# Recurrent context attention, mixture of experts, conditioned cross-attention and feed-forward block

A Trainium2 kernel in raw Bass, and a series of changes to it. Each change is traced through the code, then its result is given.

Five engine programs run in one block and are ordered only by semaphores; a `Tally` turns repeated self-waits into counts of `base + n`. Setup groups on PE fill PSUM bank `g % 8` with transposes or small matmuls, and ACT (odd groups) and DVE (even groups) evacuate them. The middle is a software pipeline over `CH` = 4 chunks: stage k interleaves the recurrent steps of chunk k with the expert units of chunk k - 1. A unit goes from PE matmuls to a `Tanh` on ACT, the `gu` product on DVE and the `hid` product on Pool, and then to `down` on PE, which accumulates in `bank(5)`. Attention over 16 batch pairs and a feed-forward loop over 4 chunks follow, and the sync engine stores each finished chunk.

## The inputs

The reference program's inputs, by name, type and shape:

~~~text
x: float32 [32, 64, 128]
cond_1024: float32 [32, 128]
ctx_1024: float32 [32, 64, 128]
L0_xcond_W_attn: float32 [64, 256]
L0_xcond_b_attn: float32 [64]
L0_xcond_W_comb: float32 [128, 256]
L0_xcond_b_comb: float32 [128]
L0_xcond_W_ih: float32 [128, 128]
L0_xcond_b_ih: float32 [128]
L0_xcond_W_hh: float32 [128, 128]
L0_xcond_b_hh: float32 [128]
L0_xcond_W_out: float32 [128, 128]
L0_xcond_b_out: float32 [128]
L0_ffn_router_w: float32 [64, 128]
L0_ffn_e_bias: float32 [64]
L0_ffn_Wg: float32 [64, 128, 64]
L0_ffn_Wu: float32 [64, 128, 64]
L0_ffn_Wd: float32 [64, 64, 128]
L0_ffn_SWg: float32 [128, 128]
L0_ffn_SWu: float32 [128, 128]
L0_ffn_SWd: float32 [128, 128]
L1_xcond_attn1_wq: float32 [128, 1024]
L1_xcond_attn1_wk: float32 [128, 1024]
L1_xcond_attn1_wv: float32 [128, 1024]
L1_xcond_attn1_wo: float32 [1024, 128]
L1_xcond_attn1_bo: float32 [128]
L1_xcond_attn2_wq: float32 [128, 1024]
L1_xcond_attn2_wk: float32 [128, 1024]
L1_xcond_attn2_wv: float32 [128, 1024]
L1_xcond_attn2_wo: float32 [1024, 128]
L1_xcond_attn2_bo: float32 [128]
L1_xcond_ff_w1: float32 [128, 1024]
L1_xcond_ff_b1: float32 [1024]
L1_xcond_ff_w2: float32 [512, 128]
L1_xcond_ff_b2: float32 [128]
L1_xcond_norm1_w: float32 [128, 256]
L1_xcond_norm1_b: float32 [256]
L1_xcond_norm2_w: float32 [128, 256]
L1_xcond_norm2_b: float32 [256]
L1_xcond_norm3_w: float32 [128, 256]
L1_xcond_norm3_b: float32 [256]
L1_ffn_weight: float32 [128, 128]
L1_ffn_disha: float32 [64, 128]
~~~

## The kernel

This version passes the check below. Parts that the changes do not touch are left out, as marked.

~~~python
from contextlib import ExitStack
import concourse.bass as bass
from concourse import mybir
F32 = mybir.dt.float32
F16 = mybir.dt.float16
ALU = mybir.AluOpType
ACT = mybir.ActivationFunctionType
AX_X = mybir.AxisListType.X
P = 128
EPS = 1e-5
SPLIT = 4097.0
TAKEN = -3.0e38
IDLE_GAPS = 4
class Tally:
    def __init__(self, engine, sem, per):
        self.engine, self.sem, self.per = engine, sem, per
        self.base, self.n = 0, 0
    def round(self, k):
        assert self.n in (0, self.per), (self.n, self.per)
        self.base, self.n = k * self.per, 0
    def end(self):
        assert self.n == self.per, (self.n, self.per)
    def mark(self, ins):
        ins.then_inc(self.sem, 1)
        self.n += 1
    def settle(self, ins):
        self.mark(ins)
        self.engine.wait_ge(self.sem, self.base + self.n)
def build(nc, ins, out):
    B, T, D = ins["x"].shape
    L = ins["ctx_1024"].shape[1]
    E, _, I = ins["L0_ffn_Wg"].shape
    TL = P // B
    NT = T // TL
    CH = 4
    TPC = NT // CH
    SPC = T // CH
    CT = SPC * B
    PAIRS = E // 2
    NPAIR = B // 2
    G = 8
    GE = E // G
    TOPG = 4
    DH = 64
    H = ins["L1_xcond_attn1_wq"].shape[1] // DH
    HP = H // 2
    FC = ins["L1_xcond_ff_w2"].shape[0] // P
    assert D == P and L == 64 and I == 64 and CT == 512 and H == 16 and TPC == 4
    ctx = ExitStack()
    with ctx:
        def sb(name, shape, dt=F32):
            return ctx.enter_context(nc.sbuf_tensor(name, shape, dt))
        def sem(name):
            return ctx.enter_context(nc.semaphore(name))
# ... lines 55 to 89 left out
        M = [sb(f"M{a}", [P, H, P]) for a in range(2)]
# ... lines 91 to 170 left out
        PT = wu_f[:, 2048:3072].rearrange("p (b r d) -> p b r d", b=2, d=P)
        OT = wu_f[:, 3072:4096].rearrange("p (h b q) -> p h b q", b=2, q=64)
        ps = ctx.enter_context(nc.psum_tensor("ps", [P, 8, 512], F32))
# ... lines 174 to 186 left out
        def apart(eng):
            eng.sem_inc(s["waited_apart"], 1)
        def bank(i):
            return ps[:, i, :]
        groups = []
        def tr(in_):
            return ("t", in_)
        groups.append(("rnn_w_in", [(0, tr(raw_attn[:, 0:D])), (L, tr(raw_attn[:, 0:D])),
                                    (2 * L, tr(raw_attn[:, D:])), (3 * L, tr(raw_attn[:, D:]))],
                       w_attnT[:, :, :].rearrange("p a b -> p (a b)"), None))
        groups.append(("rnn_w_in", [(0, tr(raw_comb[:, 0:D])), (P, tr(raw_comb[:, D:])), (2 * P, tr(raw_ih[:, :])),
                                    (3 * P, tr(raw_hh[:, :]))], w_T[:, :, :].rearrange("p a b -> p (a b)"), None))
        groups.append(("rnn_w_in", [(0, tr(raw_out[:, :])), (P, tr(raw_ffn[:, :])), (2 * P, tr(raw_cond[:, :])),
                                    (2 * P + B, tr(raw_router[:, :]))], w_T2[:, :], None))
        for g in range(4):
            groups.append(("ctx_in", [(i * P, tr(ctx_tok[:, 4 * g + i, :])) for i in range(4)],
                           ctxT[:, g * 512:(g + 1) * 512], None))
        for g in range(4):
            groups.append(("none", [(i * P, ("m", ctxT[:, (4 * g + i) * P:(4 * g + i + 1) * P], w_T[:, 1, :]))
                                    for i in range(4)],
                           encC[:, 4 * g:4 * g + 4, :].rearrange("p a b -> p (a b)"), 3 + g))
        for g in range(4):
            groups.append(("xn_ready", [(i * P, tr(xn[:, 4 * g + i, :])) for i in range(4)],
                           xnT[:, g * 512:(g + 1) * 512], None))
        N_RNN = len(groups)
        for w in range(4):
            for g in range(2):
                groups.append(("qk_in", [(i * P, tr(raw_qk[:, w, (4 * g + i) * P:(4 * g + i + 1) * P]))
                                            for i in range(4)],
                               big[:, w, 4 * g:4 * g + 4, :].rearrange("p a b -> p (a b)"), None))
        for a in range(2):
            for g in range(4):
                heads = range(8 * (g // 2) + g % 2, 8 * (g // 2) + 8, 2)
                groups.append(("none", [((h % 8 // 2) * P, ("m", big[64 * (h % 2):64 * (h % 2) + 64, 2 * a, h // 2, :],
                                                       big[64 * (h % 2):64 * (h % 2) + 64, 2 * a + 1, h // 2, :]))
                                        for h in heads],
                               M[a][:, heads[0]:heads[-1] + 1:2, :], N_RNN + 8 - 1))
        n_norm = len(groups)
        groups.append(("norm_in", [(j * B, ("m", norm_w[:, j // 2, (j % 2) * P:(j % 2 + 1) * P], condT))
                                   for j in range(6)], ss[:, :, :].rearrange("p a b -> p (a b)"), 2))
        N_SETUP = len(groups)
        def evacuated(eng, g):
            eng.wait_ge(s["setup_act"] if g % 2 else s["setup_dve"], g // 2 + 1)
        def width(items):
            last, what = items[-1]
            n = what[1].shape[0] if what[0] == "t" else what[2].shape[-1]
            return last + n
        def evac(eng, copy, g, post=None):
            need, items, dst, _ = groups[g]
            eng.wait_ge(s["setup_ps"], g + 1)
            src = bank(g % 8)[:, 0:width(items)]
            if len(dst.shape) == 3:
                src = src.rearrange("p (a b) -> p a b", b=P)
            copy(dst, src).then_inc(s["setup_act"] if g % 2 else s["setup_dve"], 1)
        GAPS = IDLE_GAPS * SPC
        PRO = {0: 0, 1: 1, 3: 2, 5: 3, 7: 4, 9: 5, 12: 6}
        UNITS = PAIRS + 1
        U0, U1 = 13, 60
        unit_gap = [U0 + (n * (U1 - U0)) // (UNITS - 1) for n in range(UNITS)]
        units_at = {g: [n for n in range(UNITS) if unit_gap[n] == g] for g in range(GAPS + 4)}
        block = ctx.enter_context(nc.Block())
        @block.sync
        def _(sp):
            xv = ins["x"].rearrange("b (n t) d -> t b n d", t=TL)
            for tl in range(TL):
                sp.dma_start(xtok[tl * B:(tl + 1) * B, :, :], xv[tl]).then_inc(s["x_in"], 16)
            for a in range(2):
                sp.dma_start(ctx_tok[a * L:(a + 1) * L, :, :],
                             ins["ctx_1024"].rearrange("(j a) l d -> a l j d", a=2)[a]).then_inc(s["ctx_in"], 16)
            for a in range(2):
                for j, w in enumerate(("wq", "wk")):
                    sp.dma_start(raw_qk[:, 2 * a + j, :], ins[f"L1_xcond_attn{a + 1}_{w}"]).then_inc(s["qk_in"], 16)
            sp.dma_start(wg[:, :, :], ins["L0_ffn_Wg"].rearrange("e h i -> h e i")).then_inc(s["moe_w_in"], 16)
            for sbuf, name in ((swg, "L0_ffn_SWg"), (swu, "L0_ffn_SWu"), (swd, "L0_ffn_SWd")):
                sp.dma_start(sbuf[:, :], ins[name]).then_inc(s["moe_w_in"], 16)
            evacuated(sp, N_SETUP - 1)
            evacuated(sp, N_SETUP - 2)
            sp.dma_start(wu[:, :, :], ins["L0_ffn_Wu"].rearrange("e h i -> h e i")).then_inc(s["moe_w_in"], 16)
            for a in range(2):
                sp.dma_start(wd[a * I:(a + 1) * I, :, :],
                             ins["L0_ffn_Wd"].rearrange("(n a) i h -> a i n h", a=2)[a]).then_inc(s["moe_w_in"], 16)
            for a in range(2):
                sp.dma_start(wv[a][:, :], ins[f"L1_xcond_attn{a + 1}_wv"]).then_inc(s["att_w_in"], 16)
                for half in range(2):
                    view = ins[f"L1_xcond_attn{a + 1}_wo"].rearrange("(r A s d) n -> A s d r n", A=2, s=2, d=DH)
                    for t in range(2):
                        sp.dma_start(wo[a][half * DH:(half + 1) * DH, t::2, :], view[half, t])\
                          .then_inc(s["att_w_in"], 16)
                sp.dma_start(bo_row[a][:, :], ins[f"L1_xcond_attn{a + 1}_bo"].unsqueeze(0)).then_inc(s["att_w_in"], 16)
            sp.dma_start(w1[:, :], ins["L1_xcond_ff_w1"]).then_inc(s["att_w_in"], 16)
            sp.dma_start(w2[:, :, :], ins["L1_xcond_ff_w2"].rearrange("(c p) n -> p c n", p=P)).then_inc(s["att_w_in"], 16)
            sp.dma_start(b1c[:, :], ins["L1_xcond_ff_b1"].rearrange("(c p) -> p c", p=P),
                         allow_slow_non_contiguous=True).then_inc(s["att_w_in"], 16)
            sp.dma_start(b2_row[:, :], ins["L1_xcond_ff_b2"].unsqueeze(0)).then_inc(s["att_w_in"], 16)
            outv = out.rearrange("b t d -> (b t) d").rearrange("(n p) d -> p n d", p=P)
            with sp.Fori(0, CH) as j:
                sp.wait_ge(s["f_out"], j + 1)
                sp.dma_start(outv[:, bass.ts(j, TPC), :], x2tok[:, bass.ts(j, TPC), :]).then_inc(s["out_stored"], 16)
            sp.wait_ge(s["out_stored"], 16 * CH)
        ATT_DMAS = 2 * (1 + 4 + 1) + 4
        RNN_DMAS = 16
        MOE_DMAS = 7
        NORM_DMAS = 6
        @block.gpsimd
        def _(pool):
            chain = [0]
            def settle(ins_):
                chain[0] += 1
                ins_.then_inc(s["pool_chain"], 1)
                pool.wait_ge(s["pool_chain"], chain[0])
            for m in (ident, ident16):
                settle(nc.gpsimd.memset(m[:, :], 0.0))
                settle(nc.gpsimd.affine_select(out=m[:, :], in_=m[:, :], compare_op=ALU.not_equal, fill=1.0, base=0,
                                               pattern=[[-1, P]], channel_multiplier=1))
            settle(nc.gpsimd.memset(tri[:, :, :], 1.0))
            settle(nc.gpsimd.affine_select(out=tri[:, :, :], in_=tri[:, :, :], compare_op=ALU.is_gt, fill=0.0, base=0,
                                           pattern=[[1, G], [-1, G]], channel_multiplier=0))
            for i, v in enumerate((SPLIT, -0.5, 0.5, EPS)):
                settle(nc.gpsimd.memset(consts[:, i:i + 1], v))
            settle(nc.gpsimd.memset(carry[:, :], 0.0))
            settle(nc.gpsimd.memset(same[:, :], 0.0))
            for tl in range(TL):
                r = slice(tl * B, (tl + 1) * B)
                for t2 in range(TL):
                    settle(nc.gpsimd.tensor_copy(same[r, t2 * B:(t2 + 1) * B], ident[r, r]))
            settle(nc.gpsimd.memset(upto[:, :], 0.0))
            for tl in range(TL):
                r = slice(tl * B, (tl + 1) * B)
                for t2 in range(tl, TL):
                    settle(nc.gpsimd.tensor_copy(upto[r, t2 * B:(t2 + 1) * B], ident[r, r]))
            ev = ebmask[:, :].rearrange("p (j a) -> p j a", a=2)
            for half in range(2):
                for a in range(2):
                    settle(nc.gpsimd.memset(ev[half * 64:(half + 1) * 64, :, a], 1.0 if a == half else 0.0))
            settle(nc.gpsimd.memset(blockmask[:, :], 1.0))
            settle(nc.gpsimd.memset(blockmask[:, :].rearrange("p (n k) -> p n k", k=32)[:, :, 0:1], 0.0))
            nc.gpsimd.memset(ones_row[:, :], 1.0).then_inc(s["consts_ready"], 2)
            pool.wait_ge(s["den0_ready"], 1)
            half_b = k_half.broadcast_to([P, NT])
            nc.gpsimd.tensor_tensor(den, var, half_b, ALU.pow).then_inc(s["den0_ready"], 1)
            def pool_chunk(k, c):
                c0 = c * TPC
                def tok(t):
                    return t[:, bass.ds(c0, TPC), :]
                def col(v):
                    return v[:, bass.ds(c0, TPC)].unsqueeze(2).broadcast_to([P, TPC, P])
                qh, ql, p, w, t, u, e = (ex[:, i, :].rearrange("p (n d) -> p n d", d=P) for i in range(7))
                q = tok(xn)
                split_b = k_split.unsqueeze(2).broadcast_to([P, TPC, P])
                add, sub, mul = ALU.add, ALU.subtract, ALU.mult
                for o, a, b, op in ((t, q, split_b, mul), (u, t, q, sub), (qh, t, u, sub), (ql, q, qh, sub),
                                    (p, q, col(den), mul), (t, qh, col(den_hi), mul), (t, t, p, sub),
                                    (w, qh, col(den_lo), mul), (t, t, w, add), (w, ql, col(den_hi), mul),
                                    (t, t, w, add), (w, ql, col(den_lo), mul), (t, t, w, add),
                                    (e, tok(cen), p, sub), (e, e, t, sub), (e, e, col(rden), mul)):
                    k.settle(nc.gpsimd.tensor_tensor(o, a, b, op))
                    apart(pool)
                k.mark(nc.gpsimd.tensor_tensor(tok(cen), q, e, add))
            pool.wait_ge(s["xn_ready"], 1)
            ex_t = Tally(pool, s["exact_ready"], 17)
            with pool.Fori(0, CH) as c:
                ex_t.round(c)
                pool_chunk(ex_t, c)
                ex_t.end()
            pool.wait_ge(s["exact_ready"], CH * 17)
            pool.wait_ge(s["setup_ps"], N_RNN)
            settle(nc.gpsimd.memset(pick, 0.0))
            for half in range(2):
                view = pick[half * E:(half + 1) * E].rearrange("p n (a i) -> p n a i", a=2)
                nc.gpsimd.affine_select(out=view, in_=view, compare_op=ALU.not_equal, fill=1.0, base=0,
                                        pattern=[[-2, PAIRS], [-1, 2], [0, I]], channel_multiplier=1)\
                  .then_inc(s["pick_ready"], 1)
            pool.wait_ge(s["pick_ready"], 2)
            def stage(m):
                t = Tally(pool, s["rstd_ready"], 2)
                t.round(m)
                pool.wait_ge(s["stats_ready"], m + 1)
                t.settle(nc.gpsimd.tensor_tensor(rstd[:, :], mv[:, :, 1], k_eps.broadcast_to([P, TPC]), ALU.add))
                t.mark(nc.gpsimd.tensor_tensor(rstd[:, :], rstd[:, :], k_rsqrt.broadcast_to([P, TPC]), ALU.pow))
                for n in range(UNITS):
                    done = m * UNITS + n
                    pool.wait_ge(s["gu_ready"], done + 1)
                    if n < PAIRS:
                        pool.wait_ge(s["cb_ready"], m * PAIRS + n + 1)
                    if n >= 2:
                        pool.wait_ge(s["y_ready"], done - 1)
                    other = cbs[:, n % 2, :] if n < PAIRS else k_half.broadcast_to([P, CT])
                    nc.gpsimd.tensor_tensor(hid[:, n % 2, :], gu[:, n % 2, :], other, ALU.mult)\
                      .then_inc(s["hid_ready"], 1)
            stage(0)
            with pool.Fori(1, CH) as m:
                stage(m)
            pool.wait_ge(s["y_ready"], CH * UNITS)
            nc.gpsimd.memset(Vbd[:, :, :, :], 0.0).then_inc(s["vbd_zero"], 1)
            with pool.Fori(0, NPAIR) as i:
                t = Tally(pool, s["a_pool"], 3)
                t.round(i)
                for n in range(3):
                    pool.wait_ge(s["a_stats"], i * 3 + n + 1)
                    t.settle(nc.gpsimd.tensor_tensor(arstd[:, :], amv[:, 1:2], k_eps, ALU.add))
                    nc.gpsimd.tensor_tensor(arstd[:, :], arstd[:, :], k_rsqrt, ALU.pow).then_inc(s["a_rstd"], 1)
                    if n > 0:
                        for b in range(2):
# ... lines 390 to 402 left out
        def _(act):
# ... lines 404 to 423 left out
            def setup(g):
                evac(act, copy, g)
            for g in range(1, N_SETUP, 2):
                setup(g)
            def rnn_exp(t):
                act.wait_ge(s["nmax_ready"], t + 1)
                nc.scalar.activation(e_sb[:, :], bank(6)[0:B, 0:2 * L], ACT.Exp, bias=nmax[:, :],
                                     accum_out=esum[:, :]).then_inc(s["exp_ready"], 1)
            def rnn_tanh(t, st):
                act.wait_ge(s["hn_ready"], t + 1)
                nc.scalar.activation(Hc[:, st, :], bank(7)[:, 64:64 + B], ACT.Tanh, bias=bh[:, :])\
                  .then_inc(s["h_ready"], 1)
            def xn_chunk(k):
                if not isinstance(k, int):
                    act.wait_ge(s["hn_ready"], k * SPC)
                nc.scalar.copy(xnc[:, :], xnT[:, bass.ds(k * CT, CT)]).then_inc(s["xnc_ready"], 1)
            def part(m, p):
                if p == 3:
                    act.wait_ge(s["tr_ready"], 2 * m + 1)
                    nc.scalar.copy(xT[:, :, bass.ds(m * SPC, SPC)].rearrange("p b t -> p t b"),
                                   bank(1).rearrange("p (t b) -> p t b", b=B)).then_inc(s["x1T_ready"], 1)
                elif p == 4:
                    act.wait_ge(s["router_ps"], m + 1)
                    nc.scalar.activation(ez[:, :, :], bank(0)[:, 0:TPC * E].rearrange("p (n e) -> p n e", e=E),
                                         ACT.Exp, scale=-1.0).then_inc(s["ez_ready"], 1)
                elif p == 6:
                    act.wait_ge(s["coefT_ps"], m + 1)
                    nc.scalar.copy(coefT[:, :], bank(4)[:, 0:256].bitcast(F16)).then_inc(s["coefT_ready"], 1)
            def unit(m, n):
                done = m * UNITS + n
                act.wait_ge(s["gu_ps"], done + 1)
                if n >= 2:
                    act.wait_ge(s["gu_ready"], done - 1)
                nc.scalar.activation(th[:, n % 2, :], bank(n % 2), ACT.Tanh, scale=0.5).then_inc(s["th_ready"], 1)
                if n < PAIRS:
                    act.wait_ge(s["cb_ps"], m * PAIRS + n + 1)
                    if n >= 2:
                        act.wait_ge(s["hid_ready"], done - 1)
                    nc.scalar.copy(cbs[:, n % 2, :], bank(4)).then_inc(s["cb_ready"], 1)
            def stage(k, rnn, moe):
                if rnn:
                    xn_chunk(k)
                for gap in range(GAPS):
                    st, place = divmod(gap, IDLE_GAPS)
                    if rnn:
                        if place == 0:
                            rnn_exp(k * SPC + st)
                        elif place == 3:
                            rnn_tanh(k * SPC + st, st)
                    if moe:
                        if gap in PRO:
                            part(k - 1, PRO[gap])
                        for n in units_at[gap]:
                            unit(k - 1, n)
            evacuated(act, 2)
            nc.scalar.copy(Hc[:, SPC - 1, :], condT).then_inc(s["h_ready"], 1)
            evacuated(act, N_RNN - 1)
            evacuated(act, N_RNN - 2)
# ... lines 482 to 485 left out
            with act.Fori(0, NPAIR) as i:
                act.wait_ge(s["x2_ready"], CH)
                nc.scalar.copy(x2s[:, :], xT[:, :, :].rearrange("p b t -> p (b t)")[:, bass.ts(i, P)]).then_inc(s["a_slices"], 1)
                nc.scalar.copy(ctxs[:, :], ctxT[:, bass.ts(i, P)]).then_inc(s["a_slices"], 1)
                act.wait_ge(s["vbd_zero"], 1)
                for a in range(2):
# ... lines 492 to 497 left out
                    for b in range(2):
                        for A in range(2):
                            src = ps[64 * b:64 * b + 64, 6:8, :].rearrange("p k (r a x) -> p (k r) a x", a=2, x=2 * DH)
                            nc.scalar.copy(
                                Vbd[64 * A:64 * A + 64, b, :, 64 * A:64 * A + 64].rearrange("p (r t) x -> p r t x", t=2),
                                src[:, :, A, :].rearrange("p r (t x) -> p r t x", t=2)).then_inc(s["a_V"], 1)
                    for b in range(2):
                        act.wait_ge(s["a_sub"], q * 2 + b + 1)
                        nc.scalar.activation(Pm[:, b, :, :], Pm[:, b, :, :], ACT.Exp, scale=1.0 / DH ** 0.5)\
                          .then_inc(s["a_exp"], 1)
                    for b in range(2):
                        act.wait_ge(s["a_PTps"], q * 2 + b + 1)
                        nc.scalar.copy(PT[:, b, :, :], bank(4 + b).rearrange("p (r x) -> p r x", x=P)).then_inc(s["a_PT"], 1)
            with act.Fori(0, CH) as j:
                for c in range(FC):
# ... lines 513 to 515 left out
                act.wait_ge(s["f_nT2"], j + 1)
                nc.scalar.copy(xn2T[:, :], bank(5)).then_inc(s["f_n2"], 1)
        @block.vector
        def _(dve):
            V = nc.vector
            chain = [0]
            def settle(ins_):
                chain[0] += 1
                ins_.then_inc(s["dve_setup"], 1)
                dve.wait_ge(s["dve_setup"], chain[0])
# ... lines 526 to 553 left out
            def split(hi, lo, a, t, u):
                settle(V.tensor_scalar(t, a, SPLIT, None, mul))
                settle(V.tensor_tensor(u, t, a, sub))
                settle(V.tensor_tensor(hi, t, u, sub))
                settle(V.tensor_tensor(lo, a, hi, sub))
# ... lines 559 to 577 left out
            def setup(g):
                evac(dve, V.tensor_copy, g)
# ... lines 580 to 604 left out
            def part(m, p):
# ... lines 606 to 618 left out
                elif p == 2:
                    dve.wait_ge(s["cnt_ready"], m + 1)
                    pt.settle(V.tensor_scalar(keep[:, :], bank(2)[:, 0:TPC], 0.0, None, ALU.is_equal))
                    dve.wait_ge(s["wout_ps"], m + 1)
                    dve.wait_ge(s["exact_ready"], CH * 17)
                    for t in range(TPC):
                        pt.mark(V.scalar_tensor_tensor(x1c[:, t, :], bank(0)[:, t * P:(t + 1) * P], keep[:, t:t + 1],
# ... lines 626 to 681 left out
                                                     score[:, :, :].rearrange("p n e -> p (n e)"), ALU.is_lt, mul))
                    pt.settle(V.tensor_reduce(csum[:, :], coef[:, :, :], AX_X, add))
                    pt.settle(V.tensor_scalar(csum[:, :], csum[:, :], 1e-20, None, add))
                    pt.settle(V.reciprocal(csum[:, :], csum[:, :]))
                    pt.settle(V.tensor_scalar(csum[:, :], csum[:, :], 2.5 * 0.5, None, mul))
                    pt.settle(V.tensor_tensor(coef[:, :, :], coef[:, :, :],
                                              csum[:, :].unsqueeze(2).broadcast_to([P, TPC, E]), mul))
                    pt.settle(V.tensor_copy(coef2[:, :, 0, :], coef[:, :, :]))
                    V.tensor_tensor(coef2[:, :, 1, :], coef[:, :, :], coef2[:, :, 0, :], sub).then_inc(s["coef_ready"], 1)
            def unit(m, n):
                done = m * UNITS + n
                dve.wait_ge(s["th_ready"], done + 1)
                if n > 0:
                    dve.wait_ge(s["gu_ready"], done)
                ut.settle(V.scalar_tensor_tensor(ga[:, :], th[:, n % 2, :], 1.0, bank(n % 2), add, mul))
                if n >= 2:
                    dve.wait_ge(s["hid_ready"], done - 1)
                V.tensor_tensor(gu[:, n % 2, :], ga[:, :], bank(2 + n % 2), mul).then_inc(s["gu_ready"], 1)
            def stage(k, rnn_on, moe):
                if rnn_on:
                    rt.round(k)
                if moe:
                    pt.round(k - 1)
                    ut.round(k - 1)
                for gap in range(GAPS + 1):
                    st, place = divmod(gap, IDLE_GAPS)
                    if rnn_on and gap < GAPS:
                        rnn(k * SPC + st, place)
                    if moe:
                        if gap in PRO:
                            part(k - 1, PRO[gap])
                        for n in units_at.get(gap - 1, []):
                            unit(k - 1, n)
                if moe:
                    m = k - 1
                    dve.wait_ge(s["gu_ready"], (m + 1) * UNITS)
                    dve.wait_ge(s["y_ready"], (m + 1) * UNITS)
                    dst = xT[:, :, bass.ds(m * SPC, SPC)].rearrange("p b t -> p t b")
                    dve.wait_ge(s["x1T_ready"], m + 1)
                    V.tensor_tensor(dst, dst, bank(5).rearrange("p (t b) -> p t b", b=B), add)\
                     .then_inc(s["x2_ready"], 1)
            stage(0, True, False)
            with dve.Fori(1, CH) as k:
                stage(k, True, True)
            stage(CH, False, True)
            evacuated(dve, n_norm)
            for j in range(6):
                last = V.tensor_scalar(ss[:, j, :], ss[:, j, :], norm_b[:, j:j + 1], 1.0 if j % 2 == 0 else 0.0, add, add)
                settle(last)
            at = Tally(dve, s["a_dve"], 15)
            with dve.Fori(0, NPAIR) as i:
                at.round(i)
                dve.wait_ge(s["a_x2T"], i + 1)
                x2ps = bank(0)[:, 0:P]
                x2 = x2tok[:, bass.ds(i, 1), :].rearrange("p n d -> p (n d)")
                at.settle(V.tensor_copy(x2, x2ps))
                def stats_of(x, n):
                    at.settle(V.bn_stats(ast[:, :], x))
                    apart(dve)
                    V.bn_aggr(amv[:, :], ast[:, :]).then_inc(s["a_stats"], 1)
                    dve.wait_ge(s["a_rstd"], i * 3 + n + 1)
                stats_of(x2ps, 0)
                at.settle(V.tensor_scalar(xin[:, :], x2ps, amv[:, 0:1], arstd[:, :], sub, mul))
                a2 = a2tok[:, bass.ds(i, 1), :].rearrange("p n d -> p (n d)")
                for a, (res, new) in enumerate(((xin[:, :], r1[:, :]), (r1[:, :], a2))):
# ... lines 747 to 758 left out
                    for b in range(2):
                        dve.wait_ge(s["a_Sps"], q * 2 + b + 1)
                        S = bank(2 + b).rearrange("p (h k) -> p h k", k=64)
                        at.settle(V.tensor_reduce(amax[:, b, :], S, AX_X, ALU.max))
                        V.tensor_tensor(Pm[:, b, :, :], S, amax[:, b, :].unsqueeze(2).broadcast_to([P, HP, 64]), sub)\
                         .then_inc(s["a_sub"], 1)
                    for b in range(2):
                        dve.wait_ge(s["a_exp"], q * 2 + b + 1)
                        at.settle(V.tensor_reduce(asum[:, b, :], Pm[:, b, :, :], AX_X, add))
                        V.reciprocal(asum[:, b, :], asum[:, b, :]).then_inc(s["a_rsum"], 1)
                    for b in range(2):
                        dve.wait_ge(s["a_Ops"], q * 2 + b + 1)
                        V.tensor_copy(OT[:, :, b, :], bank(6 + b).rearrange("p (h x) -> p h x", x=64)).then_inc(s["a_O"], 1)
                    dve.wait_ge(s["a_Wps"], q + 1)
                    last = V.tensor_tensor(new, bank(1)[:, 128:256], res, add)
                    if a == 0:
                        at.settle(last)
                    else:
                        at.mark(last)
                dve.wait_ge(s["a_dve"], at.base + at.n)
                at.end()
            ft = Tally(dve, s["f_dve"], 18)
            with dve.Fori(0, CH) as j:
                ft.round(j)
                a2 = a2tok[:, bass.ts(j, TPC), :]
                x2 = x2tok[:, bass.ts(j, TPC), :]
                def norm4(n, src):
                    for t in range(TPC):
                        ft.mark(V.bn_stats(stats[:, t, :], src[:, t, :]))
                    dve.wait_ge(s["f_dve"], ft.base + ft.n)
                    apart(dve)
                    for t in range(TPC):
                        last = V.bn_aggr(mv[:, t, :], stats[:, t, :])
                        if t < TPC - 1:
                            ft.mark(last)
                    last.then_inc(s["f_stats"], 1)
                    dve.wait_ge(s["f_rstd"], j * 2 + n + 1)
                    for t in range(TPC):
                        V.tensor_scalar(xn2c[:, t, :], src[:, t, :], mv[:, t, 0:1], rstd[:, t:t + 1], sub, mul)\
                         .then_inc(s["f_norm"], 1)
                ft.settle(V.tensor_copy(x1c[:, :, :], a2))
                norm4(0, x1c)
                dve.wait_ge(s["f_nT"], j + 1)
                v8 = bank(0).rearrange("p (b t) -> p b t", t=T)
                h8 = xn2T[:, :].rearrange("p (b t) -> p b t", t=T)
                ft.settle(V.tensor_tensor(h8, v8, ss[:, 4, bass.ds(j * 8, 8)].unsqueeze(2).broadcast_to([P, 8, T]), mul))
                V.tensor_tensor(h8, h8, ss[:, 5, bass.ds(j * 8, 8)].unsqueeze(2).broadcast_to([P, 8, T]), add)\
                 .then_inc(s["f_hT"], 1)
                for c in range(FC):
                    dve.wait_ge(s["f_gelu"], j * FC + c + 1)
                    V.scalar_tensor_tensor(hid4[:, c, :], bank(c), b1c[:, c:c + 1], th4[:, c, :], add, mul)\
                     .then_inc(s["f_hid"], 1)
                dve.wait_ge(s["f_down"], j + 1)
                x1f = x1c[:, :, :].rearrange("p n d -> p (n d)")
                ft.settle(V.tensor_tensor(x1f, bank(4), x1f, add))
                ft.settle(V.tensor_tensor(x1c[:, :, :], x1c[:, :, :], x2, add))
                norm4(1, x1c)
                dve.wait_ge(s["f_last"], j + 1)
                V.tensor_tensor(x2, x1c[:, :, :], bank(6).rearrange("p (n d) -> p n d", d=P), add)\
                 .then_inc(s["f_out"], 1)
                dve.wait_ge(s["f_out"], j + 1)
                ft.end()
        @block.tensor
        def _(pe):
            mm = nc.tensor.matmul
            need = {"rnn_w_in": 16 * 15, "ctx_in": 32, "xn_ready": 1, "qk_in": 64,
                    "norm_in": 16 * 8}
            def setup(g):
                what, items, dst, after = groups[g]
                if what != "none":
                    pe.wait_ge(s[what], need[what])
                if after is not None:
                    evacuated(pe, after)
                    evacuated(pe, after - 1)
                if g >= 8:
                    evacuated(pe, g - 8)
                for n, (col, item) in enumerate(items):
                    if item[0] == "t":
                        in_ = item[1]
                        k = in_.shape[0]
                        last = nc.tensor.transpose(bank(g % 8)[:, col:col + k], in_, ident[0:k, 0:k])
                    else:
                        last = mm(bank(g % 8)[:, col:col + item[2].shape[-1]], item[1], item[2], start=True, stop=True)
                last.then_inc(s["setup_ps"], 1)
            pe.wait_ge(s["consts_ready"], 2)
# ... lines 844 to 847 left out
            def rnn(t, st, place):
# ... lines 849 to 852 left out
                if place == 0:
                    if st == 0:
                        pe.wait_ge(s["xnc_ready"], (t + 1) if isinstance(t, int) else kk[0] + 1)
                    mm(logits, xs, w_attnT[:, 0, :], start=True, stop=False)
                    mm(logits, ones_row[0:1, 0:B], battn_row[:, :], start=False, stop=False)
# ... lines 858 to 904 left out
            def unit(m, n):
                done = m * UNITS + n
                if n == 0:
                    pe.wait_ge(s["ez_ready"], m + 1)
                    pe.wait_ge(s["x1T_ready"], m + 1)
                    pe.wait_ge(s["moe_w_in"], 16 * MOE_DMAS)
                if n >= 2:
                    pe.wait_ge(s["gu_ready"], done - 1)
                a, b = (wg[:, 2 * n:2 * n + 2, :].rearrange("p e i -> p (e i)"),
                        wu[:, 2 * n:2 * n + 2, :].rearrange("p e i -> p (e i)")) if n < PAIRS else (swg[:, :], swu[:, :])
                mm(bank(n % 2), a, xn2T[:, :], start=True, stop=True)
                mm(bank(2 + n % 2), b, xn2T[:, :], start=True, stop=True).then_inc(s["gu_ps"], 1)
                if n < PAIRS:
                    if n == 0:
                        pe.wait_ge(s["coefT_ready"], m + 1)
                        pe.wait_ge(s["pick_ready"], 2)
                    else:
                        pe.wait_ge(s["cb_ready"], m * PAIRS + n)
                    mm(bank(4), pick[:, n, :], coefT[:, :],
                       start=True, stop=True).then_inc(s["cb_ps"], 1)
            def down(m, n):
                pe.wait_ge(s["hid_ready"], m * UNITS + n + 1)
                mm(bank(5), wd[:, n, :] if n < PAIRS else swd[:, :], hid[:, n % 2, :],
                   start=(n == 0), stop=(n == UNITS - 1)).then_inc(s["y_ready"], 1)
            def stage(k, rnn_on, moe):
                kk[0] = k
                for gap in range(GAPS + 2):
                    st, place = divmod(gap, IDLE_GAPS)
                    if rnn_on and gap < GAPS:
                        rnn(k * SPC + st, st, place)
                    if moe:
                        if gap in PRO:
                            part(k - 1, PRO[gap])
                        for n in units_at.get(gap - 2, []):
                            down(k - 1, n)
                        for n in units_at[gap]:
                            unit(k - 1, n)
                if moe:
                    pe.wait_ge(s["x2_ready"], k)
            stage(0, True, False)
            with pe.Fori(1, CH) as k:
                stage(k, True, True)
            stage(CH, False, True)
            pe.wait_ge(s["att_w_in"], 16 * ATT_DMAS)
            with pe.Fori(0, NPAIR) as i:
                pe.wait_ge(s["a_slices"], i * 2 + 2)
                nc.tensor.transpose(bank(0)[:, 0:P], x2s[:, :], ident[:, :]).then_inc(s["a_x2T"], 1)
                for a in range(2):
                    q = i * 2 + a
                    src = hT if a == 0 else ctxs
                    pe.wait_ge(s["a_norm"], q + 1)
                    nc.tensor.transpose(bank(1)[:, 0:P], nrm[:, :], ident[:, :]).then_inc(s["a_nT"], 1)
                    pe.wait_ge(s["a_hT"], q * 2 + 2)
                    for g in range(4):
                        for h in range(4):
                            last = mm(bank(2 + g)[:, h * P:(h + 1) * P], M[a][:, 4 * g + h, :], hT[:, :],
                                      start=True, stop=True)
                        last.then_inc(s["a_Gps"], 1)
                    for v in range(2):
                        last = mm(bank(6 + v), src[:, :], wv[a][:, v * 512:(v + 1) * 512], start=True, stop=True)
                    last.then_inc(s["a_Vps"], 1)
                    pe.wait_ge(s["a_Gdve"], q * 2 + 2)
                    pe.wait_ge(s["a_Gact"], q * 2 + 2)
                    for b in range(2):
                        for h in range(HP):
                            last = mm(bank(2 + b)[:, h * 64:(h + 1) * 64],
                                      Gs[:, b, 2 * h:2 * h + 2, :].rearrange("p h q -> p (h q)"),
                                      src[:, b * 64:(b + 1) * 64], start=True, stop=True)
                        last.then_inc(s["a_Sps"], 1)
                    for b in range(2):
# ... lines 975 to 1021 left out
_OUT = (32, 64, 128)
def kernel(**inputs):
# ... lines 1024 to 1028 left out
    for name, value in inputs.items():
        a = np.ascontiguousarray(value)
        arrays[f"in_{name}"] = a
        aps[name] = nc.dram_tensor(f"in_{name}", a.shape, mybir.dt.from_np(a.dtype), kind="ExternalInput").ap()
    out = nc.dram_tensor("out_x", _OUT, F32, kind="ExternalOutput").ap()
# ... lines 1034 to 1037 left out
~~~

## The check

Each version is built for the chip and then run in the instruction-level simulator with its race detector on. The run must end, and the outputs must be finite and agree with the reference within bounds. A version can fail by a data race (a PSUM bank conflict among them), a semaphore race, a deadlock, NaN or inf, wrong values, a read of memory that it has not written, or a refusal by the build. The simulator fills memory that was never written with NaN and refuses most reads of bytes that still belong to an earlier tile.

## Change 1, to the kernel above

~~~diff
--- before.py
+++ after.py
@@ -216,11 +216,11 @@
                                big[:, w, 4 * g:4 * g + 4, :].rearrange("p a b -> p (a b)"), None))
         for a in range(2):
             for g in range(4):
-                heads = range(8 * (g // 2) + g % 2, 8 * (g // 2) + 8, 2)
-                groups.append(("none", [((h % 8 // 2) * P, ("m", big[64 * (h % 2):64 * (h % 2) + 64, 2 * a, h // 2, :],
+                heads = range(4 * g, 4 * g + 4)
+                groups.append(("none", [((h % 4) * P, ("m", big[64 * (h % 2):64 * (h % 2) + 64, 2 * a, h // 2, :],
                                                        big[64 * (h % 2):64 * (h % 2) + 64, 2 * a + 1, h // 2, :]))
                                         for h in heads],
-                               M[a][:, heads[0]:heads[-1] + 1:2, :], N_RNN + 8 - 1))
+                               M[a][:, 4 * g:4 * g + 4, :].rearrange("p a b -> p (a b)"), N_RNN + 8 - 1))
         n_norm = len(groups)
         groups.append(("norm_in", [(j * B, ("m", norm_w[:, j // 2, (j % 2) * P:(j % 2 + 1) * P], condT))
                                    for j in range(6)], ss[:, :, :].rearrange("p a b -> p (a b)"), 2))
@@ -234,10 +234,7 @@
         def evac(eng, copy, g, post=None):
             need, items, dst, _ = groups[g]
             eng.wait_ge(s["setup_ps"], g + 1)
-            src = bank(g % 8)[:, 0:width(items)]
-            if len(dst.shape) == 3:
-                src = src.rearrange("p (a b) -> p a b", b=P)
-            copy(dst, src).then_inc(s["setup_act"] if g % 2 else s["setup_dve"], 1)
+            copy(dst, bank(g % 8)[:, 0:width(items)]).then_inc(s["setup_act"] if g % 2 else s["setup_dve"], 1)
         GAPS = IDLE_GAPS * SPC
         PRO = {0: 0, 1: 1, 3: 2, 5: 3, 7: 4, 9: 5, 12: 6}
         UNITS = PAIRS + 1
@@ -691,7 +688,7 @@
             def unit(m, n):
                 done = m * UNITS + n
                 dve.wait_ge(s["th_ready"], done + 1)
-                if n > 0:
+                if not (isinstance(done, int) and done == 0):
                     dve.wait_ge(s["gu_ready"], done)
                 ut.settle(V.scalar_tensor_tensor(ga[:, :], th[:, n % 2, :], 1.0, bank(n % 2), add, mul))
                 if n >= 2:
@@ -714,7 +711,6 @@
                             unit(k - 1, n)
                 if moe:
                     m = k - 1
-                    dve.wait_ge(s["gu_ready"], (m + 1) * UNITS)
                     dve.wait_ge(s["y_ready"], (m + 1) * UNITS)
                     dst = xT[:, :, bass.ds(m * SPC, SPC)].rearrange("p b t -> p t b")
                     dve.wait_ge(s["x1T_ready"], m + 1)
@@ -924,6 +920,8 @@
                        start=True, stop=True).then_inc(s["cb_ps"], 1)
             def down(m, n):
                 pe.wait_ge(s["hid_ready"], m * UNITS + n + 1)
+                if n == 0 and not (isinstance(m, int) and m == 0):
+                    pe.wait_ge(s["x2_ready"], m)
                 mm(bank(5), wd[:, n, :] if n < PAIRS else swd[:, :], hid[:, n % 2, :],
                    start=(n == 0), stop=(n == UNITS - 1)).then_inc(s["y_ready"], 1)
             def stage(k, rnn_on, moe):
@@ -939,12 +937,11 @@
                             down(k - 1, n)
                         for n in units_at[gap]:
                             unit(k - 1, n)
-                if moe:
-                    pe.wait_ge(s["x2_ready"], k)
             stage(0, True, False)
             with pe.Fori(1, CH) as k:
                 stage(k, True, True)
             stage(CH, False, True)
+            pe.wait_ge(s["x2_ready"], CH)
             pe.wait_ge(s["att_w_in"], 16 * ATT_DMAS)
             with pe.Fori(0, NPAIR) as i:
                 pe.wait_ge(s["a_slices"], i * 2 + 2)
~~~

The change puts four consecutive heads in each `M` setup group with a flat evacuation, moves PE's per-stage `x2_ready` wait to the first `down` and after the loop, and moves DVE's stage-end `gu_ready` wait into `unit`. Two things are to be checked: whether the matmuls filling one bank from both partition halves of `big` never write it simultaneously, and whether `bank(5)` is read before `down` restarts it.

Each item of an `M` group is a matmul whose operands come from `big[64 * (h % 2):64 * (h % 2) + 64, ...`. Even heads contract partitions 0-63 and odd heads 64-127, so the two kinds sit in different row tiles of the PE array. The four items of a group all write `bank(g % 8)` on all 128 partitions, and their outputs differ only in columns. With `heads = range(4 * g, 4 * g + 4)` the first such group, number 15 + 8 = 23, sends heads 0, 1, 2, 3 to bank 7 from rows 0, 64, 0, 64. `setup` issues them in one loop with no wait between them. The Trainium skill's PSUM page says that different row tiles cannot access one bank at the same time and that software must order them; disjoint columns do not help. Head 1 therefore writes bank 7 unordered against head 0.

`bank(5)` is read by DVE's add, which increments `x2_ready`, and `down(m, 0)` waits for m such increments. That place holds, but setup comes first and its writes collide.

Verdict: it fails with a data race.

Result: the version failed with a data race.

~~~text
PsumBankConflict: PSUM bank conflict (core 0): PE WRITE(ps) and the earlier PE WRITE(ps) both use PSUM bank 7, partitions 0-31, and nothing orders them: the earlier instruction is PE instruction #93 and engine PE is only synchronized with PE instructions through #92. PSUM collision: two Tensor Engine matmuls from different row tiles (stationary operands at SBUF partitions 0 and 64, tiling mode 64x128) write the same PSUM bank quadrant (partitions 0-127 and 0-127) without ordering. The PE array runs different row tiles of one tiling mode concurrently; on trn2 this is NRT error 1004 (PSUM_COLLISION) at 4 or more fp32 columns per matmul and silently wrong sums at 1-2 columns. Order the two with a semaphore wait, or put them on different banks. (neuron-cc's scheduler fences such pairs, in a pass concourse does not run; Tile serializes the accesses to each PSUM bank.)
[cut]
~~~

## Change 2, to the kernel above

~~~diff
--- before.py
+++ after.py
@@ -18,8 +18,6 @@
     def round(self, k):
         assert self.n in (0, self.per), (self.n, self.per)
         self.base, self.n = k * self.per, 0
-    def end(self):
-        assert self.n == self.per, (self.n, self.per)
     def mark(self, ins):
         ins.then_inc(self.sem, 1)
         self.n += 1
@@ -347,7 +345,6 @@
             with pool.Fori(0, CH) as c:
                 ex_t.round(c)
                 pool_chunk(ex_t, c)
-                ex_t.end()
             pool.wait_ge(s["exact_ready"], CH * 17)
             pool.wait_ge(s["setup_ps"], N_RNN)
             settle(nc.gpsimd.memset(pick, 0.0))
@@ -691,7 +688,7 @@
             def unit(m, n):
                 done = m * UNITS + n
                 dve.wait_ge(s["th_ready"], done + 1)
-                if n > 0:
+                if not (isinstance(done, int) and done == 0):
                     dve.wait_ge(s["gu_ready"], done)
                 ut.settle(V.scalar_tensor_tensor(ga[:, :], th[:, n % 2, :], 1.0, bank(n % 2), add, mul))
                 if n >= 2:
@@ -714,7 +711,6 @@
                             unit(k - 1, n)
                 if moe:
                     m = k - 1
-                    dve.wait_ge(s["gu_ready"], (m + 1) * UNITS)
                     dve.wait_ge(s["y_ready"], (m + 1) * UNITS)
                     dst = xT[:, :, bass.ds(m * SPC, SPC)].rearrange("p b t -> p t b")
                     dve.wait_ge(s["x1T_ready"], m + 1)
@@ -728,7 +724,7 @@
             for j in range(6):
                 last = V.tensor_scalar(ss[:, j, :], ss[:, j, :], norm_b[:, j:j + 1], 1.0 if j % 2 == 0 else 0.0, add, add)
                 settle(last)
-            at = Tally(dve, s["a_dve"], 15)
+            at = Tally(dve, s["a_dve"], 4 + 2 * (2 + 2 + 1))
             with dve.Fori(0, NPAIR) as i:
                 at.round(i)
                 dve.wait_ge(s["a_x2T"], i + 1)
@@ -776,8 +772,7 @@
                     else:
                         at.mark(last)
                 dve.wait_ge(s["a_dve"], at.base + at.n)
-                at.end()
-            ft = Tally(dve, s["f_dve"], 18)
+            ft = Tally(dve, s["f_dve"], 2 * (4 + 3) + 1 + 1 + 1)
             with dve.Fori(0, CH) as j:
                 ft.round(j)
                 a2 = a2tok[:, bass.ts(j, TPC), :]
@@ -816,8 +811,6 @@
                 dve.wait_ge(s["f_last"], j + 1)
                 V.tensor_tensor(x2, x1c[:, :, :], bank(6).rearrange("p (n d) -> p n d", d=P), add)\
                  .then_inc(s["f_out"], 1)
-                dve.wait_ge(s["f_out"], j + 1)
-                ft.end()
         @block.tensor
         def _(pe):
             mm = nc.tensor.matmul
@@ -924,6 +917,8 @@
                        start=True, stop=True).then_inc(s["cb_ps"], 1)
             def down(m, n):
                 pe.wait_ge(s["hid_ready"], m * UNITS + n + 1)
+                if n == 0 and not (isinstance(m, int) and m == 0):
+                    pe.wait_ge(s["x2_ready"], m)
                 mm(bank(5), wd[:, n, :] if n < PAIRS else swd[:, :], hid[:, n % 2, :],
                    start=(n == 0), stop=(n == UNITS - 1)).then_inc(s["y_ready"], 1)
             def stage(k, rnn_on, moe):
@@ -939,12 +934,11 @@
                             down(k - 1, n)
                         for n in units_at[gap]:
                             unit(k - 1, n)
-                if moe:
-                    pe.wait_ge(s["x2_ready"], k)
             stage(0, True, False)
             with pe.Fori(1, CH) as k:
                 stage(k, True, True)
             stage(CH, False, True)
+            pe.wait_ge(s["x2_ready"], CH)
             pe.wait_ge(s["att_w_in"], 16 * ATT_DMAS)
             with pe.Fori(0, NPAIR) as i:
                 pe.wait_ge(s["a_slices"], i * 2 + 2)
~~~

The change removes `Tally.end` and the closing `f_out` wait, writes the `at` and `ft` totals as sums, and relocates the `gu_ready` and `x2_ready` waits around the stages. Two things are to be checked: whether the totals given to `at` and `ft` equal the increments each round makes on `a_dve` and `f_dve`, and whether `x1c` is rewritten only after the previous round's last read.

The sum `4 + 2 * (2 + 2 + 1)` is 14. The removed `at.end()` asserted `self.n == self.per` at 15, and no line that marks `at` is edited, so a trip makes 15 increments on `a_dve`. In trip 1 `round` sets `base` to 14 while the semaphore already stands at 15. The copy into `x2` waits for 15, which is met before it runs, and raises the count to 16. `at.settle(V.bn_stats(ast[:, :], x))` waits for 14 + 2 = 16, which the copy alone satisfies. `apart(dve)` only increments a semaphore, so `V.bn_aggr(amv[:, :], ast[:, :])` reads `ast` with nothing ordering it behind `bn_stats`. The Trainium skill's VectorE page states that the drain does not make a same-engine read after write safe.

`ft` has the same fault: 2 * 7 marks and four settles make 18, and the sum gives 17. `x1c` also loses its guard, since its copy at the top of a round no longer follows a wait on `f_out`. Both lie in the feed-forward loop, behind attention on DVE's queue, so `ast` is met first.

Verdict: it fails with a data race.

Result: the version failed with a data race.

~~~text
RaceCondition: Single-core race (core 0)
READ(ast) without proper synchronization with prior op WRITE(ast) which is DVE instruction #1069, but this READ is only synchronized with DVE instructions through #1068.
Prior Instruction I-3103 : DVE BNStats wait:S[a_dve]>=R[DVE_tmp_3100] out=[dt.float32@ast_set:[[6, 128], [1, 6]]] in=[dt.float32@ps_set:[[4096, 128], [1, 128]]]  update:S[a_dve]++1
Current Instruction I-3108 : DVE BNStatsAggregate out=[dt.float32@amv_set:[[2, 128], [1, 2]]] in=[dt.float32@ast_set:[[6, 128], [1, 6]]]  update:S[a_stats]++1
~~~

## Change 3, to the kernel above

~~~diff
--- before.py
+++ after.py
@@ -691,7 +691,7 @@
             def unit(m, n):
                 done = m * UNITS + n
                 dve.wait_ge(s["th_ready"], done + 1)
-                if n > 0:
+                if not (isinstance(done, int) and done == 0):
                     dve.wait_ge(s["gu_ready"], done)
                 ut.settle(V.scalar_tensor_tensor(ga[:, :], th[:, n % 2, :], 1.0, bank(n % 2), add, mul))
                 if n >= 2:
@@ -714,7 +714,6 @@
                             unit(k - 1, n)
                 if moe:
                     m = k - 1
-                    dve.wait_ge(s["gu_ready"], (m + 1) * UNITS)
                     dve.wait_ge(s["y_ready"], (m + 1) * UNITS)
                     dst = xT[:, :, bass.ds(m * SPC, SPC)].rearrange("p b t -> p t b")
                     dve.wait_ge(s["x1T_ready"], m + 1)
@@ -939,12 +938,11 @@
                             down(k - 1, n)
                         for n in units_at[gap]:
                             unit(k - 1, n)
-                if moe:
-                    pe.wait_ge(s["x2_ready"], k)
             stage(0, True, False)
             with pe.Fori(1, CH) as k:
                 stage(k, True, True)
             stage(CH, False, True)
+            pe.wait_ge(s["x2_ready"], CH)
             pe.wait_ge(s["att_w_in"], 16 * ATT_DMAS)
             with pe.Fori(0, NPAIR) as i:
                 pe.wait_ge(s["a_slices"], i * 2 + 2)
~~~

The change moves DVE's stage-end `gu_ready` wait to the start of `unit`, and replaces PE's per-stage `x2_ready` wait with one wait for `CH` after the last stage. Two things are to be checked: whether DVE's read of `bank(5)` is ordered before the next stage's first `down` overwrites it, and whether `ga` is rewritten only after the previous stage's last `gu` product has read it.

DVE ends stage m - 1 with the add that reads `bank(5)`; `unit(m, 0)` stands later on its queue and ends in the product that increments `gu_ready`. Pool's `pool.wait_ge(s["gu_ready"], done + 1)` asks for m * UNITS + 1 before its own product increments `hid_ready`, and `down(m, 0)` waits for `hid_ready` at m * UNITS + 1. The Trainium skill's pages give VectorE a strict FIFO queue into one streaming eight-stage pipe, so the later product's increment means that the add has taken its inputs. `down` restarts `bank(5)` only after that. Before attention, `pe.wait_ge(s["x2_ready"], CH)` asks for 4, one increment from each of four stages.

`unit` now waits for `gu_ready` at `done` = m * UNITS + n unless `done` is the Python integer 0. In the loop m is a register, so the wait is always emitted. At n = 0 it asks for m * UNITS. Each stage makes UNITS increments, one per product, so that count includes the last product of stage m - 1. Its read of `ga` is complete before `ga` is rewritten.

Verdict: it passes the check.

Result: the version passed the check.

## Change 4, to the kernel above

~~~diff
--- before.py
+++ after.py
@@ -691,7 +691,7 @@
             def unit(m, n):
                 done = m * UNITS + n
                 dve.wait_ge(s["th_ready"], done + 1)
-                if n > 0:
+                if not (isinstance(done, int) and done == 0):
                     dve.wait_ge(s["gu_ready"], done)
                 ut.settle(V.scalar_tensor_tensor(ga[:, :], th[:, n % 2, :], 1.0, bank(n % 2), add, mul))
                 if n >= 2:
@@ -714,7 +714,6 @@
                             unit(k - 1, n)
                 if moe:
                     m = k - 1
-                    dve.wait_ge(s["gu_ready"], (m + 1) * UNITS)
                     dve.wait_ge(s["y_ready"], (m + 1) * UNITS)
                     dst = xT[:, :, bass.ds(m * SPC, SPC)].rearrange("p b t -> p t b")
                     dve.wait_ge(s["x1T_ready"], m + 1)
@@ -924,6 +923,8 @@
                        start=True, stop=True).then_inc(s["cb_ps"], 1)
             def down(m, n):
                 pe.wait_ge(s["hid_ready"], m * UNITS + n + 1)
+                if n == 0 and not (isinstance(m, int) and m == 0):
+                    pe.wait_ge(s["x2_ready"], m)
                 mm(bank(5), wd[:, n, :] if n < PAIRS else swd[:, :], hid[:, n % 2, :],
                    start=(n == 0), stop=(n == UNITS - 1)).then_inc(s["y_ready"], 1)
             def stage(k, rnn_on, moe):
~~~

The change moves DVE's stage-end `gu_ready` wait to the start of `unit`, and adds an `x2_ready` wait before the first `down` of later stages while keeping PE's stage-end wait. Two things are to be checked: whether `ga` is rewritten only after the previous stage's last `gu` product has read it, and whether `x2_ready` can reach `m` before PE waits for it in `down`.

`ga` is written by the settled `scalar_tensor_tensor` in `unit` and read by the product that increments `gu_ready`, UNITS times per stage. The new condition emits `dve.wait_ge(s["gu_ready"], done)` whenever `done` is not the Python integer 0, and in the loop it is a register expression. At n = 0 the wait asks for m * UNITS, a count that needs every product of stages 0 to m - 1. The last reader of `ga` has therefore completed before the first write of stage m. For m = 0 the wait asks for 0 and passes.

`down(m, 0)` asks for `x2_ready` at m. PE calls it from `stage(k, ...)` with m = k - 1, and the retained line `pe.wait_ge(s["x2_ready"], k)` closed the preceding expert stage by asking for that same m. DVE's add there needs `y_ready` at m * UNITS, from `down` calls that PE had already issued, and `x1T_ready` at m, which PE itself awaited at that stage's first unit. The count is present on arrival, so the added wait cannot block.

Verdict: it passes the check.

Result: the version passed the check.

## Change 5, to the kernel above

~~~diff
--- before.py
+++ after.py
@@ -924,6 +924,8 @@
                        start=True, stop=True).then_inc(s["cb_ps"], 1)
             def down(m, n):
                 pe.wait_ge(s["hid_ready"], m * UNITS + n + 1)
+                if n == 0 and not (isinstance(m, int) and m == 0):
+                    pe.wait_ge(s["x2_ready"], m)
                 mm(bank(5), wd[:, n, :] if n < PAIRS else swd[:, :], hid[:, n % 2, :],
                    start=(n == 0), stop=(n == UNITS - 1)).then_inc(s["y_ready"], 1)
             def stage(k, rnn_on, moe):
@@ -945,6 +947,7 @@
             with pe.Fori(1, CH) as k:
                 stage(k, True, True)
             stage(CH, False, True)
+            pe.wait_ge(s["x2_ready"], CH)
             pe.wait_ge(s["att_w_in"], 16 * ATT_DMAS)
             with pe.Fori(0, NPAIR) as i:
                 pe.wait_ge(s["a_slices"], i * 2 + 2)
~~~

The change adds a PE wait on `x2_ready` before the first `down` of later stages and another for `CH` before attention, keeping the existing stage-end wait. Two things are to be checked: whether the count `m` asked for in `down` is reachable in every stage, including the looped one where `m` is a register, and whether `x2_ready` reaches `CH` without needing further PE work.

`down` is called with m = k - 1. The loop `pe.Fori(1, CH)` gives register values 0, 1 and 2, and `stage(CH, False, True)` gives the integer 3. The new waits thus ask for `x2_ready` at 0, 1, 2 and 3, and 0 passes at once. Each earlier expert stage ended in the kept line `pe.wait_ge(s["x2_ready"], k)`, asking for 1, 2 and 3 before PE went on. Every count asked for in `down` has therefore been seen already.

DVE increments `x2_ready` once per expert stage, three times in its loop and once in `stage(CH, False, True)`, so the total is `CH` = 4. The fourth add waits for `gu_ready` and `y_ready` at 4 * UNITS and `x1T_ready` at 4. The last unit is placed at gap 60 and its `down` at gap 62, inside `range(GAPS + 2)` = 66, so PE has issued all the `y_ready` increments, and DVE's own products make the `gu_ready` ones. PE itself awaited `x1T_ready` at 4 at that stage's first unit. The stage-end wait already asks for 4, and the new wait follows it with no PE instruction between.

Verdict: it passes the check.

Result: the version passed the check.

## Change 6, on top of change 3

~~~diff
--- before.py
+++ after.py
@@ -691,7 +691,7 @@
             def unit(m, n):
                 done = m * UNITS + n
                 dve.wait_ge(s["th_ready"], done + 1)
-                if not (isinstance(done, int) and done == 0):
+                if n > 0:
                     dve.wait_ge(s["gu_ready"], done)
                 ut.settle(V.scalar_tensor_tensor(ga[:, :], th[:, n % 2, :], 1.0, bank(n % 2), add, mul))
                 if n >= 2:
@@ -714,6 +714,7 @@
                             unit(k - 1, n)
                 if moe:
                     m = k - 1
+                    dve.wait_ge(s["gu_ready"], (m + 1) * UNITS)
                     dve.wait_ge(s["y_ready"], (m + 1) * UNITS)
                     dst = xT[:, :, bass.ds(m * SPC, SPC)].rearrange("p b t -> p t b")
                     dve.wait_ge(s["x1T_ready"], m + 1)
@@ -775,8 +776,7 @@
                     else:
                         at.mark(last)
                 dve.wait_ge(s["a_dve"], at.base + at.n)
-                at.end()
-            ft = Tally(dve, s["f_dve"], 18)
+            ft = Tally(dve, s["f_dve"], 2 * (4 + 3) + 1 + 1 + 1)
             with dve.Fori(0, CH) as j:
                 ft.round(j)
                 a2 = a2tok[:, bass.ts(j, TPC), :]
@@ -815,8 +815,6 @@
                 dve.wait_ge(s["f_last"], j + 1)
                 V.tensor_tensor(x2, x1c[:, :, :], bank(6).rearrange("p (n d) -> p n d", d=P), add)\
                  .then_inc(s["f_out"], 1)
-                dve.wait_ge(s["f_out"], j + 1)
-                ft.end()
         @block.tensor
         def _(pe):
             mm = nc.tensor.matmul
~~~

The change restores DVE's stage-end `gu_ready` wait and the `n > 0` condition, drops `at.end()`, `ft.end()` and the closing `f_out` wait, and writes the `ft` total as a sum. Two things are to be checked: whether `x1c` is rewritten only after the previous round's last read, and whether the total given to `ft` equals the increments each round makes on `f_dve`.

The last reader of `x1c` in round j is `V.tensor_tensor(x2, x1c[:, :, :], bank(6)...)`, which increments `f_out`. The only DVE wait on that count, `dve.wait_ge(s["f_out"], j + 1)`, is deleted. The next DVE instruction is the first of round j + 1, `ft.settle(V.tensor_copy(x1c[:, :, :], a2))`, which overwrites the same tile; `settle` waits only after issuing it. The Trainium skill's VectorE page says that an op which is not held starts before the pipe ahead of it has emptied. Both ops cover all 128 partitions from quadrant 0 and take no pointer scalar, so the copy is not held. From j = 1 its write has no order against the read.

`f_dve` gets 4 + 3 marks from each of two `norm4` calls and four settles, 18 in all, while the sum for `ft` is 17. In round 1 `base` is 17 and the semaphore already stands at 18, so each settle is one increment short. That second fault begins with the wait behind the copy, so the write of `x1c` is met first.

Verdict: it fails with a data race.

Result: the version failed with a data race.

~~~text
RaceCondition: Single-core race (core 0)
WRITE(ex) without proper synchronization with prior op READ(ex) which is DVE instruction #1701, but this WRITE is only synchronized with DVE instructions through #1700.
Prior Instruction I-3401 : DVE TensorTensor wait:S[f_last]>=R[DVE_tmp_3332] out=[dt.float32@xn_set:R[DVE_tmp_3376][[2048, 128], [1, 512]]] in=[dt.float32@ex_set:[[3584, 128], [1, 512]], dt.float32@ps_set+3072:[[4096, 128], [1, 512]]] op=AluOpType.add  update:S[f_out]++1
Current Instruction I-3297 : DVE TensorCopy out=[dt.float32@ex_set:[[3584, 128], [1, 512]]] in=[dt.float32@cen_set:R[DVE_tmp_3304][[2048, 128], [1, 512]]]  update:S[f_dve]++1
~~~

## Change 7, on top of change 5

~~~diff
--- before.py
+++ after.py
@@ -714,7 +714,6 @@
                             unit(k - 1, n)
                 if moe:
                     m = k - 1
-                    dve.wait_ge(s["gu_ready"], (m + 1) * UNITS)
                     dve.wait_ge(s["y_ready"], (m + 1) * UNITS)
                     dst = xT[:, :, bass.ds(m * SPC, SPC)].rearrange("p b t -> p t b")
                     dve.wait_ge(s["x1T_ready"], m + 1)
@@ -941,8 +940,6 @@
                             down(k - 1, n)
                         for n in units_at[gap]:
                             unit(k - 1, n)
-                if moe:
-                    pe.wait_ge(s["x2_ready"], k)
             stage(0, True, False)
             with pe.Fori(1, CH) as k:
                 stage(k, True, True)
~~~

The change deletes DVE's stage-end `gu_ready` wait and PE's stage-end `x2_ready` wait, leaving the `x2_ready` waits in `down` and before attention. Two things are to be checked: whether the `y_ready` wait orders the last read of `ga` before the next stage's first `unit` rewrites it, and whether every bank PE overwrites early in the next stage has already been read.

`unit(m, 0)` writes `ga` with no `gu_ready` wait of its own, but DVE closed stage m - 1 with `dve.wait_ge(s["y_ready"], (m + 1) * UNITS)`, which for that stage asks for m * UNITS. The last of those increments comes from `down(m - 1, UNITS - 1)`, which waits for `hid_ready` at m * UNITS. Pool makes that increment after waiting for `gu_ready` at m * UNITS, a count that includes the last product reading `ga`. The rewrite comes after it.

That last `down` sits at gap 62, before any PE work of the next stage, and its wait also covers the unit banks. DVE's products have read banks 2 and 3 and follow the settled reads of banks 0 and 1. ACT's `Tanh` reads came earlier still, since DVE waits for `th_ready`. Pool waited for `cb_ready`, so ACT has copied `bank(4)`. `bank(5)` is read by DVE's add, which increments `x2_ready`, and `down(m, 0)` waits for m of these. The wait for `CH` covers the final add before attention.

Verdict: it passes the check.

Result: the version passed the check.
